# Two-layer graph attention over edges with normalisation and feed-forward

A Trainium2 kernel in raw Bass, and a series of changes to it. Each change is traced through the code, then its result is given.

The kernel runs five raw engine streams (SP, Pool, ACT, DVE and PE) through node and edge phases, and `end_phase` makes all five meet between phases. In an edge phase, 440 pairs of a 512-edge step and a 128-node window are handled in 55 chunks of 8, and tables such as `pair_tab` and `step_tab` tell the engines which step and window a pair uses. SP loads queries, edge features and index rows, ACT builds one-hot matrices, PE forms queries and sums per node in PSUM, and DVE computes scores, masks and running sums. The sums of one chunk overlap the scores of the next. Semaphores such as `q`, `score`, `landed` and `agg` order the engines, and `drain` orders instructions within an engine.

## The inputs

The reference program's inputs, by name, type and shape:

~~~text
x: float32 [6250, 256]
src: int32 [200000]
dst: int32 [200000]
edge_attr_64: float32 [200000, 64]
edge_weight: float32 [200000]
L0_gnn_W_edge: float32 [64, 64]
L0_gnn_W_n2m: float32 [128, 256]
L0_gnn_Wq: float32 [128, 128]
L0_gnn_bq: float32 [128]
L0_gnn_Wk: float32 [128, 128]
L0_gnn_bk: float32 [128]
L0_gnn_Wv: float32 [128, 128]
L0_gnn_bv: float32 [128]
L0_gnn_We: float32 [128, 64]
L0_gnn_Wskip: float32 [128, 128]
L0_gnn_bskip: float32 [128]
L0_gnn_Wbeta: float32 [1, 384]
L0_gnn_W_m2n: float32 [256, 128]
L1_gnn_wq: float32 [256, 256]
L1_gnn_bq: float32 [256]
L1_gnn_wk: float32 [256, 256]
L1_gnn_bk: float32 [256]
L1_gnn_wv: float32 [256, 256]
L1_gnn_bv: float32 [256]
L1_gnn_ws: float32 [256, 256]
L1_gnn_bs: float32 [256]
L1_gnn_we: float32 [1, 1]
L1_gnn_be: float32 [1]
L1_gnn_g1: float32 [256]
L1_gnn_b1: float32 [256]
L1_gnn_g2: float32 [256]
L1_gnn_b2: float32 [256]
L1_gnn_w_ff1: float32 [256, 512]
L1_gnn_b_ff1: float32 [512]
L1_gnn_w_ff2: float32 [512, 256]
L1_gnn_b_ff2: float32 [256]
~~~

## The kernel

This version passes the check below. Parts that the changes do not touch are left out, as marked.

~~~python
from contextlib import ExitStack
import numpy as np
import concourse.bass as bass
from concourse import mybir
F32, BF16, I32 = mybir.dt.float32, mybir.dt.bfloat16, mybir.dt.int32
ALU = mybir.AluOpType
ACT = mybir.ActivationFunctionType
ENGINE = mybir.EngineType
AX = mybir.AxisListType
P = 128
N, E, D = 6250, 200000, 256
DM, DR, HEADS = 128, 64, 4
OUTC = DM // HEADS
NW = -(-N // P)
NP = NW * P
JT = 4
SUPER = JT * P
NS = -(-E // SUPER)
EP = NS * SUPER
CH = 8
NI = CH * JT
NC = -(-(NS + NW - 1) // CH)
NPAIR = NC * CH
SG = -(-NS // P)
BIG = 1e30
PLACES = 4
ACCS = 4
OHS = 4
LEAD = 5
SUMMED = (((), (), (0,), (1, 2), (3,), (4, 5), (6,), (7,)),
          ((), (), (0,), (1,), (2, 3), (4,), (5, 6), (7,)))
ONE_HOTS = ((), (), (2, 3), (4,), (5, 6), (7,), (), ())
SLOTS = 2 * CH
NO_NODE = 1 << 20
BY_DVE = 2
U = 4
EPS = 1e-5
def after(eng, sem, value):
    if not (isinstance(value, int) and value <= 0):
        eng.wait_ge(sem, value)
def stand_by(eng, gate, sem, value):
    if isinstance(value, int):
        after(eng, sem, value)
    else:
        eng.wait_ge(sem, value)
        eng.sem_inc(gate, 1)
def build(nc, a, out):
    ctx = ExitStack()
    with ctx:
        def sb(name, shape, dt=F32):
            return ctx.enter_context(nc.sbuf_tensor(name, shape, dt))
        def sem(name):
            return ctx.enter_context(nc.semaphore(name))
        def dram(name, shape, dt=F32):
            return nc.dram_tensor(name, shape, dt, kind="Internal").ap()
# ... lines 56 to 70 left out
        sel_ht = {4: sb("sel_ht4", [4, P]), 1: sb("sel_ht1", [1, P])}
        minus_half = sb("minus_half", [P, 1])
        zero_rows = sb("zero_rows", [P, D + 1])
        w_n2m = sb("w_n2m", [P, 2, DM])
        w_qkvs = sb("w_qkvs", [P, 4 * DM])
        b_qkvs = sb("b_qkvs", [P, 4 * DM])
        w_edge = sb("w_edge", [DR, 2 * DR])
        w_et = sb("w_et", [DR, DM])
        w_c = sb("w_c", [P, 2 * DM])
        w_beta = sb("w_beta", [P, 3, DM])
        w_gate = sb("w_gate", [P, 2, DM])
        w_m2n = sb("w_m2n", [P, D])
        w_q1 = sb("w_q1", [P, 2, D])
        b_q1 = sb("b_q1", [P, 2])
        w_k1t = sb("w_k1t", [P, 2, D + 1])
# ... lines 86 to 92 left out
        BV, BS, G1, B1, G2, B2, BF2 = range(7)
        sched = sb("sched", [P, SG, 3], I32)
        sched_w = sb("sched_w", [P, SG, 3], I32)
        sched_f = sb("sched_f", [P, SG, 3])
        n_win = sb("n_win", [P, SG])
        d_win = sb("d_win", [P, SG])
        start = sb("start", [P, SG])
        base_tab = sb("base_tab", [P, NPAIR])
        node_tab = sb("node_tab", [P, NPAIR])
        keep_tab = sb("keep_tab", [P, NPAIR])
        pair_tab = sb("pair_tab", [1, NPAIR, 2], I32)
        land_tab = sb("land_tab", [1, NPAIR, 2], I32)
        slot_tab = sb("slot_tab", [1, NPAIR], I32)
        step_tab = sb("step_tab", [1, NPAIR], I32)
        start_tab = sb("start_tab", [1, SG * P], I32)
        src_all = sb("src_all", [P, NS * JT], I32)
        last_pair = sb("last_pair", [P, 4])
        last_int = sb("last_int", [1, P], I32)
        ps = ctx.enter_context(nc.psum_tensor("ps", [P, 8, 512], F32))
        idx = [sb(f"idx{b}", [P, CH, 3 * JT], I32) for b in range(2)]
        dst_row = [sb(f"dst_row{b}", [P, SUPER], I32) for b in range(PLACES)]
        ea = [sb(f"ea{b}", [P, SUPER]) for b in range(PLACES)]
        pair_no, t_of, w_of = [dst_row[b][:, 0:NPAIR].bitcast(F32) for b in range(3)]
        row_i, slot_i, even_i = (dst_row[3][0:1, 0:NPAIR], ea[0][0:1, 0:NPAIR].bitcast(I32),
                                 ea[1][0:1, 0:NPAIR].bitcast(I32))
        fresh, rest = ea[2][:, 0:NPAIR], ea[3][:, 0:NPAIR]
        ew = [i[:, :, 2 * JT:3 * JT].bitcast(F32) for i in idx]
        rows = sb("rows", [P, SLOTS * JT * (D + 1)])
        space = [rows[:, b * CH * JT * (D + 1):(b + 1) * CH * JT * (D + 1)] for b in range(2)]
        kv_rows = rows[:, 0:SLOTS * JT * D].rearrange("p (s j n) -> p s j n", s=SLOTS, j=JT)
        x1_rows = rows[:, :].rearrange("p (s j n) -> p s j n", s=SLOTS, j=JT)
        HB = SUPER // 2
        place = [sb(f"place{b}", [P, HB + 3 * (D + 1) // 2 + 1]) for b in range(PLACES)]
# ... lines 126 to 175 left out
        def norm_buffers():
            return [slot_buffers(n) for n in (6, 2, 1, 1)]
# ... lines 178 to 199 left out
        def end_phase(eng, n):
            eng.drain().then_inc(s_phase, 1)
            eng.wait_ge(s_phase, 5 * n)
        def held(ap, slot):
            return ap[:, bass.ds(slot, 1), :, :].rearrange("p o j n -> p (o j) n")
        def load_row(engine, ap, low=None, top=None, because=None):
            return nc.values_load_multi_w_load_instructions(ap, engines=[engine], min_val=low, max_val=top,
                                                            skip_runtime_bounds_check_because=because)[1]
        def load_slots(engine, c):
            return zip(range(CH * c, CH * c + CH),
                       load_row(engine, slot_tab[0:1, CH * c:CH * c + CH], 0, SLOTS - 1, "the table holds t & 15"))
        def window(ap, w):
            return ap[bass.ds(w, 1)].rearrange("o p c -> (o p) c")
        def node_rows(ap, w):
            return ap[bass.ds(w * P, P), :]
        def slots(name):
            return [sem(f"{name}{b}") for b in range(U)]
# ... lines 217 to 223 left out
        def turns(b):
            return -(-(NW - b) // U)
        def loaded2(b, k):
            return 48 * (turns(b) + k)
# ... lines 228 to 262 left out
        def chunks(eng, emit):
            emit(0, 0, True, False)
            for c in range(1, NC):
                emit(c, c % 2, True, True)
            emit(NC, NC % 2, False, True)
        def loads_done(L, c, st):
            return L.loads_before + 16 * (CH // PLACES * c + st // PLACES + 1)
        def more(c, st):
            return not (isinstance(c, int) and CH * c + st >= NPAIR)
        def pipeline(eng, *items):
# ... lines 273 to 283 left out
            for n in range(min(0, *lags), NW + max(lags)):
                step(n)
        def q_ps(L, b):
            if L.H == HEADS:
                return ps[:, 2 * b, :]
            return ps[:, 2 * b:2 * b + 2, :].rearrange("p k n -> p (k n)")
        def e_ps(b):
            return ps[:, 2 * b + 1, :]
        def agg_ps(L, b):
            return ps[:, 4 + b, 0:L.AW]
# ... lines 294 to 297 left out
        def _(sp):
            gate = sem("sp_gate")
            def wait(s, value):
                stand_by(sp, gate, s, value)
# ... lines 302 to 316 left out
            def n0_load(w, b, k):
                wait(n0["m"], w - U + 1)
                sp.dma_start(nx[b][:, :, :], a["xT"][:, :, bass.ds(w * P, P)]).then_inc(n0["load"][b], 16)
            def n0_store_q(w, b, k):
                wait(n0["kv"], w + 1)
                sp.dma_start(window(q0_d, w), nbig[b][:, 0:DM]).then_inc(n0["store"][b], 16)
            pipeline(sp, (n0_load, -3), (n0_store_q, 1))
            for b in range(U):
# ... lines 325 to 328 left out
            def edge_loads(L):
                s = L.s
                def free_idx(c):
                    wait(s["masked"], c - 1)
                def load_idx(c, par, steps):
                    for st in steps:
                        if st % 4 == 0:
                            g = CH * c + st
                            idx_steps.update(zip(range(g, g + 4), load_row(ENGINE.SP, step_tab[0:1, g:g + 4])))
                        wait(s_idx[st], 16 * c)
                        t = idx_steps.pop(CH * c + st)
                        sp.dma_start(idx[par][:, st, :], a["idx"][bass.ds(t, 1)].rearrange("o p c -> (o p) c"))\
                          .then_inc(s_idx[st], 16)
                def keep_idx(c, par):
                    for st in range(CH):
                        wait(s_idx[st], 16 * (c + 1))
                    sp.dma_start(window(idx_d, c), idx[par][:, :, :].rearrange("p s j -> p (s j)")).then_inc(s_kept, 16)
                def load_idx_chunk(c, par):
                    wait(s_idx[0], L.idx_before + 16 * c)
                    sp.dma_start(idx[par][:, :, :].rearrange("p s j -> p (s j)"), window(idx_d, c)).then_inc(s_idx[0], 16)
                landing, pair_rows, idx_steps = {}, {}, {}
                def load_pair(g, par, st):
                    place = st % PLACES
                    if g % 4 == 0:
                        four = load_row(ENGINE.SP, pair_tab[0:1, g:g + 4, :].rearrange("o g n -> o (g n)"))
                        both = load_row(ENGINE.SP, land_tab[0:1, g:g + 4, :].rearrange("o g n -> o (g n)"), 64, 64 * NS)
                        pair_rows.update((g + m, four[2 * m:2 * m + 2]) for m in range(4))
                        landing.update((g + m, both[2 * m:2 * m + 2]) for m in range(4))
                    w, te = pair_rows.pop(g)
                    b = place
                    sp.dma_start(L.qw[place], window(L.q_d, w))\
                      .then_inc(s["ld_q"][b], 16)
                    if L is L0:
                        sp.dma_start(ea[place][:, 0:HB], window(a["ea2"], te))\
                          .then_inc(s["ld_ea"][b], 16)
                def load_ahead(c, par, st):
                    g = CH * c + st
                    wait(s["q"], g - 1)
                    load_pair(g + 2, (par + (st + 2) // CH) % 2, (st + 2) % CH)
                def tell_landed(g):
                    even, odd = landing.pop(g)
                    sp.wait_ge(s["gathered"][0], even)
                    sp.wait_ge(s["gathered"][1], odd)
                    sp.sem_inc(s["landed"], 1)
                def emit(c, par, scores, sums):
                    if not scores:
                        return
                    last = isinstance(c, int) and c == NC - 1
# ... lines 377 to 403 left out
            def n1_load(w, b, k):
                wait(n1["x1"], w - U + 1)
                sp.dma_start(nacc[b][:, 0:L0.AW], window(acc0_d, sp.value_load(last_int[0:1, bass.ds(w, 1)]))).then_inc(n1["load"][b], 16)
                sp.dma_start(nxr[b][:, :], window(xr_d, w)).then_inc(n1["load"][b], 16)
                sp.dma_start(nrow[b][:, :], node_rows(a["x"], w)).then_inc(n1["load"][b], 16)
            def n1_store_x1(w, b, k):
                wait(n1["x1"], w + 1)
                sp.dma_start(node_rows(x1_d, w), nres[b][:, 0:D]).then_inc(n1["store"][b], 16)
            def n1_store_q(w, b, k):
                wait(n1["split"], w + 1)
                sp.dma_start(window(q1_d, w).rearrange("p (k n) -> p k n", k=3), nq[b][:, :, :])\
                  .then_inc(n1["store"][b], 16)
# ... lines 416 to 421 left out
            def n2_load(w, b, k):
                wait(n2["tp"], w - U + 1)
                wait(n2["skip"], w - U + 1)
                wait(n2["load"][b], loaded2(b, k))
                sp.dma_start(nacc[b][:, :], window(acc1_d, sp.value_load(last_int[0:1, bass.ds(w, 1)]))).then_inc(n2["load"][b], 16)
                sp.dma_start(nrow[b][:, :], node_rows(x1_d, w)).then_inc(n2["load"][b], 16)
            def n2_load_again(w, b, k):
                wait(roots2[2][0], w - U + 1)
                wait(n2["load"][b], loaded2(b, k) + 32)
                sp.dma_start(nagain[b][:, :], node_rows(x1_d, w)).then_inc(n2["load"][b], 16)
            def n2_store(w, b, k):
                wait(n2["res"], w + 1)
                sp.dma_start(node_rows(out, w), nres[b][:, 0:D]).then_inc(n2["store"][b], 16)
# ... lines 435 to 501 left out
                def stage(w, b, k):
                    pool.wait_ge(var_ready, w + 1)
                    pool.tensor_tensor(rstd[b][:, :], ve[b][:, :], minus_half[:, :], ALU.pow).then_inc(rstd_ready, 1)
# ... lines 505 to 507 left out
            def n1_split(w, b, k):
                pool.wait_ge(n1["low"], w + 1)
                pool.tensor_copy(nq[b][:, 1, :], nlow[b][:, :])
                pool.drain()
                pool.tensor_tensor(nq[b][:, 2, :], nlow[b][:, :], nq[b][:, 1, :], ALU.subtract).then_inc(n1["split"], 1)
# ... lines 513 to 518 left out
            def n2_skip(w, b, k):
                pool.wait_ge(n2["load"][b], loaded2(b, k) + 32)
                after(pool, roots2[0][0], w - U + 1)
                pool.tensor_tensor(nskip[b][:, :], nrow[b][:, :], rows1[:, BS, :], ALU.add).then_inc(n2["skip"], 1)
            def n2_x2_bias(w, b, k):
                pool.wait_ge(n2["x2"], w + 1)
                after(pool, roots2[1][0], w - U + 1)
                pool.tensor_tensor(nup[b][:, :], nx2[b][:, :], rows1[:, BF2, :], ALU.add).then_inc(n2["up"], 1)
            def n2_x1_bias(w, b, k):
                pool.wait_ge(n2["load"][b], loaded2(b, k + 1))
                pool.tensor_tensor(nagain[b][:, :], nagain[b][:, :], rows1[:, B2, :], ALU.add).then_inc(n2["end"], 1)
# ... lines 530 to 532 left out
        def _(act):
            gate = sem("act_gate")
            def wait(s, value):
                stand_by(act, gate, s, value)
            act.wait_ge(s_iota, 2)
            act.wait_ge(s_wcp, 1)
            act.activation(w_c[0:DR, 0:DM], ps[0:DR, 7, 0:DM], ACT.Copy)
            act.activation(w_c[DR:P, DM:2 * DM], ps[DR:P, 7, 0:DM], ACT.Copy).then_inc(s_wc, 1)
            def n0_messagesT(w, b, k):
                wait(n0["m"], w + 1)
                wait(n0["big"], w - U + 1)
                act.activation(nT[b][:, 0, :], ps[:, 2 * b, 0:P], ACT.Copy).then_inc(n0["mT"], 1)
            def n0_store_kv(w, b, k):
                wait(n0["kv"], w + 1)
                act.dma_start(node_rows(kv_d, w), nres[b][:, 0:2 * DM]).then_inc(n0["store"][b], 16)
                act.dma_start(window(xr_d, w), nxr[b][:, :]).then_inc(n0["store"][b], 16)
            pipeline(act, (n0_messagesT, 0), (n0_store_kv, 1))
            end_phase(act, 1)
            def edge(L):
                s = L.s
                step_of = {}
                def load_row_of(g):
                    if g >= NPAIR:
                        return
                    if g % 4 == 0:
                        step_of.update(zip(range(g, g + 4), load_row(ENGINE.Activation, step_tab[0:1, g:g + 4])))
                    if g % CH == 4:
                        wait(s["first"], g // CH + 1)
                    act.dma_start(dst_row[g % PLACES][:, :], a["dst_row"][bass.ds(step_of.pop(g), 1), :].partition_broadcast(P))\
                       .then_inc(s["ld_row"][g % PLACES], 16)
                def spread_nodes(c, st):
                    c, st = c + st // CH, st % CH
                    g = CH * c + st
                    wait(s["ld_row"][st % PLACES], loads_done(L, c, st))
                    wait(s["q"], g - PLACES + 1)
                    act.activation(L.oht[st % PLACES], dst_row[st % PLACES][:, :], ACT.Abs, scale=-1.0,
                                   bias=node_tab[:, bass.ds(g, 1)])
                def spread_nodes_end(c, st):
                    c, st = c + st // CH, st % CH
                    act.activation(L.oht[st % PLACES], L.oht[st % PLACES], ACT.Relu, scale=-1.0, bias=ones[:, 0:1])\
                       .then_inc(s["oht"], 1)
                    load_row_of(CH * c + st + 2)
                def edge_nodes(c, par, st, first=0):
                    for j in range(first, JT):
                        act.activation(oh[:, st % OHS, j, :], iota_row[:, :], ACT.Abs, scale=-1.0,
                                       bias=rel[par][:, st, j:j + 1])
                def weigh_nodes(par, st):
                    for j in range(BY_DVE, JT):
                        n, o = st * JT + j, oh[:, st % OHS, j, :]
                        i = act.activation(o, o, ACT.Relu, scale=prob_neg[par][:, n:n + 1], bias=prob[par][:, n, 0:1])
                    i.then_inc(s["msgp"], 1)
                def edge_nodes_end(first, count):
                    o = oh[:, first % OHS:first % OHS + count, :, :]
                    act.activation(o, o, ACT.Relu, scale=-1.0, bias=ones[:, 0:1])
                def messages(c, par, st):
                    wait(s["agg"], CH * c + st - OHS + 1)
                    act.activation(msg[st % OHS][:, :, :].rearrange("p j (h c) -> p j h c", h=HEADS)[:, :, :, OUTC],
                                   prob[par][:, st * JT:(st + 1) * JT, :], ACT.Copy).then_inc(s["msgp"], 1)
                def store(c, st):
                    g, b = CH * c + st, st % 2
                    after(act, s["acc"], g + 1)
                    after(act, s["stored"][b], 16 * (CH // 2 * c + st // 2))
                    act.dma_start(window(L.acc_d, g), acc[st % ACCS][:, 0:L.AW]).then_inc(s["stored"][b], 16)
                def emit(c, par, scores, sums):
                    past, pp = c - 1, 1 - par
                    one_hot = scores
                    if one_hot and not sums:
                        for g in range(2):
                            load_row_of(g)
                        for st in range(2):
                            spread_nodes(c, st)
                        act.drain()
                        for st in range(2):
                            spread_nodes_end(c, st)
                    if sums:
                        wait(s["turned"], past + 1)
                        act.activation(pen_r[0:L.R, 0:P], turn_ps[0:L.R, P:2 * P], ACT.Copy).then_inc(s["pens"], 1)
                        if not (isinstance(past, int) and past == 0):
                            for r in L.summed[CH - 2] + L.summed[CH - 1]:
                                store(past - 1, r)
                    if one_hot:
                        for st in (2, 3):
                            spread_nodes(c, st)
                        act.drain()
                        for st in (2, 3):
                            spread_nodes_end(c, st)
                    if sums and L is L0:
                        wait(s["agg"], CH * past - OHS + 2)
                        edge_nodes(past, pp, 0)
                        edge_nodes(past, pp, 1)
                        act.drain()
                        edge_nodes_end(0, 2)
# ... lines 625 to 634 left out
                    for st in range(2, CH):
# ... lines 636 to 641 left out
                        spreads = one_hot and more(c, st + 2)
                        if spreads:
                            spread_nodes(c, st + 2)
                        if spreads or weighed_here:
                            act.drain()
                        if spreads:
                            spread_nodes_end(c, st + 2)
                        for r in weighed_here:
                            weigh_nodes(pp, r)
                        ahead = ONE_HOTS[st] if sums and L is L0 else ()
                        for r in ahead:
                            wait(s["agg"], CH * past + r - OHS + 1)
                            edge_nodes(past, pp, r)
# ... lines 655 to 665 left out
            def n1_gate(w, b, k):
                wait(n1["z"], w + 1)
                act.activation(nz[b][:, 3:4], nz[b][:, 0:1], ACT.Exp, scale=-1.0).then_inc(n1["en"], 1)
            def n1_mixedT(w, b, k):
                wait(n1["tp"], w + 1)
                act.activation(nT[b][:, 0, :], ps[:, 2 * b, 0:P], ACT.Copy).then_inc(n1["tc"], 1)
            def n1_x1T(w, b, k):
                wait(n1["xt"], w + 1)
                act.activation(nT[b][:, 2:4, :], ps[:, 2 * b, 0:2 * P].rearrange("p (k n) -> p k n", k=2), ACT.Copy)\
                   .then_inc(n1["xc"], 1)
# ... lines 676 to 681 left out
            def n1_high(w, b, k):
                wait(n1["qk"], w + 1)
                act.activation(nq[b][:, 0, :], ps[:, 2 * b, 0:D + 1], ACT.Copy, scale=D ** -0.5).then_inc(n1["high"], 1)
            pipeline(act, (n1_high, 4), (n1_x1T, 3), (n1_qT, 3), (n1_mixedT, 1), (n1_gate, 0))
            end_phase(act, 3)
            edge(L1)
            end_phase(act, 4)
            def n2_T(w, b, k):
                wait(n2["tp"], w + 1)
                act.activation(nT[b][:, :, :], ps[:, 2 * b, :].rearrange("p (k n) -> p k n", k=4), ACT.Copy)\
                   .then_inc(n2["tc"], 1)
            def n2_x2T(w, b, k):
                wait(n2["xt"], w + 1)
                act.activation(nT[b][:, 0:2, :], ps[:, 2 * b, 0:2 * P].rearrange("p (k n) -> p k n", k=2), ACT.Copy)\
                   .then_inc(n2["xc"], 1)
# ... lines 697 to 704 left out
        def _(v):
# ... lines 706 to 749 left out
            v.drain()
            v.tensor_scalar(last_pair[:, 0:1], last_pair[:, 3:4], float(NPAIR), None, ALU.add)
            v.drain().then_inc(s_begun, 1)
            v.wait_ge(s_pairs, 2)
            v.tensor_copy(last_int[:, :], ps[0:1, 3, 0:P])
            v.drain().then_inc(s_tab, 1)
            v.wait_ge(s_iota, 2)
            t0, new = t_of[0:1, :], fresh[0:1, :]
            v.tensor_copy(step_tab[0:1, :], t0)
            v.tensor_scalar(pair_tab[0:1, :, 0], w_of[0:1, :], float(NW - 1), None, ALU.min)
            v.memset(fresh[0:1, 0:1], 0.0)
            v.tensor_tensor(fresh[0:1, 1:NPAIR], t_of[0:1, 1:NPAIR], t_of[0:1, 0:NPAIR - 1], ALU.is_equal)
            v.tensor_scalar(rest[0:1, :], t0, -1.0, float(NS), ALU.mult, ALU.add)
            v.tensor_copy(row_i, t0)
            v.drain()
            v.tensor_tensor(new, new, rest[0:1, :], ALU.mult)
            v.tensor_scalar(slot_i, row_i, SLOTS - 1, None, ALU.bitwise_and)
            v.tensor_scalar(even_i, row_i, 1, None, ALU.arith_shift_right)
            v.drain()
            v.tensor_tensor(pair_tab[0:1, :, 1], t0, new, ALU.add)
            v.tensor_copy(slot_tab[0:1, :], slot_i)
            v.tensor_scalar(land_tab[0:1, :, 0], even_i, 64.0, 64.0, ALU.mult, ALU.add)
            v.tensor_scalar(row_i, row_i, 1.0, None, ALU.add)
            v.drain()
            v.tensor_scalar(row_i, row_i, 1, None, ALU.arith_shift_right)
            v.drain()
            v.tensor_scalar(land_tab[0:1, :, 1], row_i, 64.0, 64.0, ALU.mult, ALU.max)
            v.drain()
            v.wait_ge(s_w, 16 * N_WEIGHTS)
            v.tensor_tensor(w_gate[:, 0, :], w_beta[:, 0, :], w_beta[:, 2, :], ALU.add)
            v.tensor_tensor(w_gate[:, 1, :], w_beta[:, 1, :], w_beta[:, 2, :], ALU.subtract)
            v.tensor_scalar(b_qkvs[:, 0:DM], b_qkvs[:, 0:DM], OUTC ** -0.5, None, ALU.mult)
# ... lines 782 to 792 left out
            def edge(L):
                s, H, R = L.s, L.H, L.R
                slot = {}
                def first_node(c, par):
                    v.wait_ge(s["ld_row"][0], loads_done(L, c, 0))
                    v.tensor_tensor(rel_first[par][0:H, :], dst_row[0][0:H, 0:1], base_tab[0:H, bass.ds(CH * c, 1)],
                                    ALU.subtract).then_inc(s["first"], 1)
                def add_edges(c, par, st):
                    b = st % 2
# ... lines 802 to 806 left out
                def products(c, par, st):
                    v.wait_ge(s["q"], CH * c + st + 1)
                    half = prod[:, :, st % 2 * DM:(st % 2 + 1) * DM]
                    v.tensor_tensor(half, held(kv_rows, slot[CH * c + st])[:, :, 0:DM],
                                    q_ps(L, st % 2).rearrange("p (j n) -> p j n", j=JT), ALU.mult)
                def scores_of(c, par, st):
                    v.tensor_reduce(score[par][:, st * JT:(st + 1) * JT, :],
                                    prod[:, :, st % 2 * DM:(st % 2 + 1) * DM]
                                    .rearrange("p j (h n) -> p j h n", h=HEADS), AX.X, ALU.add)\
                     .then_inc(s["score"], 1)
                def dots(c, par, st):
                    g, b = CH * c + st, st % 2
                    x1 = held(x1_rows, slot.pop(g))
                    v.wait_ge(s["landed"], g + 1)
                    v.wait_ge(s["q"], g + 1)
                    for j in range(JT):
                        i = v.scalar_tensor_tensor(
                            out=prod[:, j, :], in0=x1[:, j, 0:D], scalar=1.0, in1=q_ps(L, b)[:, j * D:(j + 1) * D],
                            op0=ALU.mult, op1=ALU.mult, accum_out=score[par][:, st * JT + j, 0:1])
                    i.then_inc(s["score"], 1)
                def mask(c, par):
                    for st in range(CH if L is L0 else 1):
                        v.wait_ge(L.idx_sem[st], L.idx_before + 16 * (c + 1))
                    dst = idx[par][:, :, 0:JT]
                    before = idx[par][:, :, JT:2 * JT]
                    relc = rel[par][:, :, :]
                    flat = relc.rearrange("p s j -> p (s j)")
                    after(v, s["agg"], CH * (c - 1))
                    v.tensor_tensor(relc, dst, base_tab[:, bass.ds(CH * c, CH)].unsqueeze(2).to_broadcast([P, CH, JT]),
                                    ALU.subtract)
                    v.tensor_tensor(same[:, :].rearrange("p (s j) -> p s j", j=JT), dst, before, ALU.is_equal)
                    yield
                    after(v, s["turned"], c)
                    v.tensor_scalar(pen[:, :, 0:H], same[:, :].unsqueeze(2).to_broadcast([P, NI, H]), -1.0, BIG,
                                    ALU.add, ALU.mult)
                    v.tensor_scalar(inside[:, :], flat, 0.0, None, ALU.is_ge)
                    yield
                    v.scalar_tensor_tensor(inside[:, :], flat, float(P), inside[:, :], ALU.is_lt, ALU.mult)
                    yield
                    v.tensor_scalar(outside[:, :], inside[:, :], -1.0, BIG, ALU.add, ALU.mult)
# ... lines 847 to 906 left out
                def shrink_first(c):
                    v.wait_ge(s["shrink"], c + 1)
                    v.scalar_tensor_tensor(shrink_d[0:H, 0:H], ident[0:H, 0:H], shrink[0:H, 0:1], ident[0:H, 0:H],
                                           ALU.mult, ALU.subtract).then_inc(s["so_in"], 1)
# ... lines 911 to 931 left out
                def accumulate(c, st):
                    g, b = CH * c + st, st % 2
                    old = acc_scaled if st == 0 else acc[(st - 1) % ACCS]
                    v.wait_ge(s["agg"], g + 1)
                    after(v, s["stored"][b], 16 * (CH // 2 * c + st // 2 - ACCS // 2 + 1))
                    v.scalar_tensor_tensor(acc[st % ACCS][:, 0:L.AW], old[:, 0:L.AW], keep_tab[:, bass.ds(g, 1)], agg_ps(L, b),
                                           ALU.mult, ALU.add).then_inc(s["acc"], 1)
                def emit(c, par, scores, sums):
# ... lines 940 to 951 left out
                    def sum_and_scan_tiles(c, par):
                        if L is L0 and not (isinstance(c, int) and c == 0):
                            accumulate(c - 1, CH - 1)
                        scan_tiles(c, par)
                    parts = iter((sum_and_scan_tiles, scan_ends, scan_carried, subtract))
                    for st in range(CH):
                        if sums and st == 0 and L is L1:
                            next(parts)(past, pp)
                        if scores:
                            if L is L0:
                                if st > 0:
                                    scores_of(c, par, st - 1)
                                products(c, par, st)
                            else:
                                dots(c, par, st)
                        if sums and st == 2 and L is L0:
                            shrink_first(past)
                        if sums and st < 2 and not (st == 0 and L is L1):
                            next(parts)(past, pp)
                        if scores and L is L0 and st + 1 < CH:
                            if not sums or st >= 2:
                                v.drain()
# ... lines 974 to 982 left out
                        if st == 5 and more(c + 1, 0):
                            slot.update(load_slots(ENGINE.DVE, c + 1))
                        if st >= 2:
                            next(masking, None)
                        if sums and st == 2:
                            shrink_sums(past)
                        for m, r in enumerate(L.summed[st - 1] if sums and st else ()):
                            if m:
                                v.drain()
                            accumulate(past, r)
                        v.drain()
                    if scores and L is L0:
                        scores_of(c, par, CH - 1)
                    if not scores:
                        accumulate(past, CH - 1)
                    v.drain()
                chunks(v, emit)
            edge(L0)
            end_phase(v, 2)
# ... lines 1002 to 1009 left out
            def normal(out_, h, w, b, norm):
                _, rstd_ready, _, mv, _, rstd = norm
                v.wait_ge(rstd_ready, w + 1)
                return v.tensor_scalar(out_, h, mv[b][:, 0:1], rstd[b][:, 0:1], ALU.subtract, ALU.mult)
            def heads(ap):
                return ap.rearrange("p (h c) -> p h c", h=HEADS)
# ... lines 1016 to 1021 left out
                def gate_sum(m, part, z):
                    return v.tensor_tensor_reduce(out=mixed[b], in0=part, in1=w_gate[:, m, :], scale=1.0, scalar=z,
                                                  op0=ALU.mult, op1=ALU.add, accum_out=nz[b][:, m:m + 1])
# ... lines 1025 to 1042 left out
            def n1_residual(w, b, k):
                v.wait_ge(n1["y"], w + 1)
                v.tensor_tensor(nh[b][:, :], nrow[b][:, :], ps[:, 2 * b + 1, 0:D], ALU.add)
                yield from moments(nh[b][:, :], b, roots1[0])
            def n1_norm(w, b, k):
                after(v, n1["store"][b], 32 * k)
                normal(nres[b][:, 0:D], nh[b][:, :], w, b, roots1[0]).then_inc(n1["x1"], 1)
                yield
            def n1_low(w, b, k):
# ... lines 1052 to 1060 left out
            def n2_weights(w, b, k):
                v.wait_ge(n2["load"][b], loaded2(b, k) + 32)
                v.tensor_scalar(nden[b][:, 0:1], nacc[b][:, D:D + 1], 1e-12, None, ALU.max)
                yield
                v.reciprocal(nden[b][:, 1:2], nden[b][:, 0:1])
# ... lines 1066 to 1071 left out
            def n2_attended(w, b, k):
                v.wait_ge(n2["lin"], w + 1)
                v.tensor_tensor(natt[b][:, :], nskip[b][:, :], ps[:, 2 * b + 1, 0:D], ALU.add)
                yield from moments(natt[b][:, :], b, roots2[0])
# ... lines 1076 to 1082 left out
            def n2_forward(w, b, k):
                v.wait_ge(n2["f"], w + 1)
                v.wait_ge(n2["up"], w + 1)
                v.tensor_tensor(nffn[b][:, :], nup[b][:, :], ps[:, 2 * b, 0:D], ALU.add)
                yield from moments(nffn[b][:, :], b, roots2[1])
# ... lines 1088 to 1095 left out
            def n2_norm3(w, b, k):
                after(v, n2["store"][b], 16 * k)
                normal(nres[b][:, 0:D], nend[b][:, :], w, b, roots2[2]).then_inc(n2["res"], 1)
                yield
            pipeline(v, [(n2_forward, 4), (n2_mean, 0), (n2_norm1, 2), (n2_norm2, 5), (n2_norm3, 6), (n2_weights, -1), (n2_attended, 1)])
        @block.tensor
        def _(pe):
            gate = sem("pe_gate")
            def mm(out_, lhsT, rhs, first=True, last=True):
                return pe.matmul(out_, lhsT=lhsT, rhs=rhs, start=first, stop=last)
            pe.wait_ge(s_cst, 2)
# ... lines 1107 to 1112 left out
            for gcol in range(SG):
                mm(ps[0:1, 4, gcol * P:(gcol + 1) * P], start[:, gcol:gcol + 1], ident[:, :])
            for bank, part in ((1, begun), (2, stepped)):
                for gcol in range(SG):
                    i = mm(ps[:, bank, 0:NPAIR], ones[:, :], part[:, gcol, :], gcol == 0, gcol == SG - 1)
            i.then_inc(s_pairs, 1)
            pe.wait_ge(s_w, 16 * N_WEIGHTS)
            mm(ps[:, 7, 0:DM], w_edge[:, :], w_et[:, :]).then_inc(s_wcp, 1)
            pe.wait_ge(s_begun, 2)
            mm(ps[0:1, 3, 0:P], last_pair[:, 0:1], ident[:, :]).then_inc(s_pairs, 1)
            pe.wait_ge(s_tab, 1)
            pe.wait_ge(s_wc, 1)
            def n0_messages(w, b, k):
                pe.wait_ge(n0["load"][b], 16 * (k + 1))
                after(pe, n0["mT"], w - U + 1)
                for m in range(2):
                    i = mm(ps[:, 2 * b, 0:P], w_n2m[:, m, :], nx[b][:, m, :], m == 0, m == 1)
                i.then_inc(n0["m"], 1)
            def n0_project(w, b, k):
                pe.wait_ge(n0["mT"], w + 1)
                after(pe, n0["kv"], w - U + 1)
                mm(ps[:, 2 * b + 1, :], nT[b][:, 0, :], w_qkvs[:, :]).then_inc(n0["big"], 1)
            pipeline(pe, (n0_messages, 0), (n0_project, 1))
            end_phase(pe, 1)
            def edge(L):
                s, H, R = L.s, L.H, L.R
                slot = {}
                def edge_keys(c, st):
                    c, st = c + st // CH, st % CH
                    g, b = CH * c + st, st % 2
                    if L is L0:
                        after(pe, s["added"], g - 1)
                        pe.wait_ge(s["ld_ea"][st % PLACES], loads_done(L, c, st))
                        for j in range(JT // 2):
                            i = mm(e_ps(b)[:, 2 * j * DM:2 * (j + 1) * DM], ea[st % PLACES][:, j * P:(j + 1) * P], w_c[:, :])
                        i.then_inc(s["e"], 1)
                def queries_ready(c, st):
                    pe.wait_ge(s["ld_q"][st % PLACES], loads_done(L, c, st))
                    pe.wait_ge(s["oht"], CH * c + st + 1)
                def queries(c, par, st):
                    c, st = c + st // CH, st % CH
                    g, b = CH * c + st, st % 2
                    after(pe, s["score"], g - 1)
                    queries_ready(c, st)
                    for j in range(JT):
# ... lines 1158 to 1177 left out
                def arrange(c):
                    stand_by(pe, gate, s["ends"], c + 1)
                    mm(arr_ps[0:H, :], sel_h[H][0:R, :], spread[0:R, :, :].rearrange("p m n -> p (m n)"))\
                        .then_inc(s["arranged"], 1)
                def carry_back(c):
                    stand_by(pe, gate, s["carries"], c + 1)
                    mm(back_ps[0:R, :], sel_ht[H][0:H, 0:R], carry[0:H, :, :].rearrange("p m n -> p (m n)"))\
                        .then_inc(s["spreadback"], 1)
                def turn_back(c):
                    stand_by(pe, gate, s["full"], c + 1)
                    pe.transpose(turn_ps[:, 2 * P:2 * P + R], full[0:R, :], ident[0:R, 0:R]).then_inc(s["fullT"], 1)
                def shrink_first(c):
                    stand_by(pe, gate, s["so_in"], c + 1)
                    mm(so_ps[:, 0:H], first_oh[0:H, :], shrink_d[0:H, 0:H]).then_inc(s["so"], 1)
                def back(c, par, st):
                    g, b = CH * c + st, st % 2
# ... lines 1194 to 1199 left out
                    i.then_inc(s["agg"], 1)
                def emit(c, par, scores, sums):
                    past, pp = c - 1, 1 - par
                    if not sums:
# ... lines 1204 to 1250 left out
            def n1_mixedT(w, b, k):
                pe.wait_ge(n1["mix"], w + 1)
                pe.transpose(ps[:, 2 * b, 0:P], nbig[b][:, DM:2 * DM], ident[:, :]).then_inc(n1["tp"], 1)
            def n1_out(w, b, k):
                pe.wait_ge(n1["tc"], w + 1)
                mm(ps[:, 2 * b + 1, 0:D], nT[b][:, 0, :], w_m2n[:, :]).then_inc(n1["y"], 1)
            def n1_x1T(w, b, k):
                pe.wait_ge(n1["x1"], w + 1)
                for m in range(2):
                    i = pe.transpose(ps[:, 2 * b, m * P:(m + 1) * P], nres[b][:, m * P:(m + 1) * P], ident[:, :])
                i.then_inc(n1["xt"], 1)
# ... lines 1262 to 1306 left out
N_WEIGHTS = 17
def kernel(x, src, dst, edge_attr_64, edge_weight, **w):
    import concourse.bacc as bacc
    from concourse.bass_utils import run_bass_kernel_spmd
    def arr(v):
        return np.asarray(v)
    def halves(m):
        m = arr(m)
        return m.reshape(-1, P, m.shape[1]).transpose(1, 0, 2)
    x, src, dst = arr(x), arr(src), arr(dst)
    xp = np.zeros((NP, D), x.dtype)
    xp[:N] = x
    def padded(v, fill):
        p = np.full((EP,) + v.shape[1:], fill, v.dtype)
        p[:E] = v
        return p
    def tiles(v):
        return v.reshape(NS, JT, P).transpose(0, 2, 1)
# ... lines 1325 to 1331 left out
    sched[:, 2] = -1
    lasts = [min(SUPER * (t + 1), E) - 1 for t in range(NS)]
    sched[:NS, 0] = dst[::SUPER]
    sched[:NS, 1] = dst[lasts]
    sched[1:NS, 2] = dst[lasts[:-1]]
    sched = sched.reshape(SG, P, 3).transpose(1, 0, 2)
    k1t = np.concatenate([arr(w["L1_gnn_wk"]).T, arr(w["L1_gnn_bk"])[:, None]], axis=1)
    arrays = {
        "xT": xp.T.reshape(2, P, NP).transpose(1, 0, 2), "x": xp, "idx": idx, "src": tiles(padded(src, 0)).transpose(1, 0, 2).reshape(P, NS * JT), "dst_row": dstp.reshape(NS, SUPER),
        "ea2": np.concatenate([padded(arr(edge_attr_64), 0).reshape(NS, 2, 2, P, DR).transpose(0, 2, 4, 1, 3).reshape(NS, P, 2 * P),
                               np.zeros((1, P, 2 * P), np.float32)]),
        "sched": sched,
        "w_n2m": halves(arr(w["L0_gnn_W_n2m"]).T),
        "w_qkvs": np.concatenate([arr(w["L0_gnn_" + n]).T for n in ("Wq", "Wk", "Wv", "Wskip")], axis=1),
        "b_qkvs": np.concatenate([arr(w["L0_gnn_" + n]) for n in ("bq", "bk", "bv", "bskip")])[None],
        "w_edge": np.concatenate([arr(w["L0_gnn_W_edge"])] * 2, axis=1), "w_et": arr(w["L0_gnn_We"]).T, "w_beta": arr(w["L0_gnn_Wbeta"]),
        "w_m2n": arr(w["L0_gnn_W_m2n"]).T, "w_q1": halves(w["L1_gnn_wq"]),
        "b_q1": arr(w["L1_gnn_bq"]).reshape(2, P).T, "w_k1t": halves(k1t), "w_v1": halves(w["L1_gnn_wv"]),
        "w_s1": halves(w["L1_gnn_ws"]), "w_f1": halves(w["L1_gnn_w_ff1"]), "b_f1": arr(w["L1_gnn_b_ff1"]).reshape(4, P).T,
        "w_f2": halves(w["L1_gnn_w_ff2"]),
        "rows1": np.concatenate([arr(w["L1_gnn_" + n]) for n in ("bv", "bs", "g1", "b1", "g2", "b2", "b_ff2")])[None],
        "we_be": np.concatenate([arr(w["L1_gnn_we"]).reshape(-1), arr(w["L1_gnn_be"])])[None],
    }
    arrays = {n: np.ascontiguousarray(v) for n, v in arrays.items()}
    nc = bacc.Bacc("TRN2", target_bir_lowering=False, num_devices=1, dynamic_dma_scratch_size=32768)
    aps = {n: nc.dram_tensor("in_" + n, v.shape, mybir.dt.from_np(v.dtype), kind="ExternalInput").ap()
           for n, v in arrays.items()}
    out = nc.dram_tensor("out", (NP, D), F32, kind="ExternalOutput").ap()
# ... lines 1360 to 1363 left out
~~~

## The check

Each version is built for the chip and then run in the instruction-level simulator with its race detector on. The run must end, and the outputs must be finite and agree with the reference within bounds. A version can fail by a data race (a PSUM bank conflict among them), a semaphore race, a deadlock, NaN or inf, wrong values, a read of memory that it has not written, or a refusal by the build. The simulator fills memory that was never written with NaN and refuses most reads of bytes that still belong to an earlier tile.

## Change 1, to the kernel above

~~~diff
--- before.py
+++ after.py
@@ -74,9 +74,9 @@
         w_n2m = sb("w_n2m", [P, 2, DM])
         w_qkvs = sb("w_qkvs", [P, 4 * DM])
         b_qkvs = sb("b_qkvs", [P, 4 * DM])
-        w_edge = sb("w_edge", [DR, 2 * DR])
+        w_edge = sb("w_edge", [DR, DR])
         w_et = sb("w_et", [DR, DM])
-        w_c = sb("w_c", [P, 2 * DM])
+        w_c = sb("w_c", [P, DM])
         w_beta = sb("w_beta", [P, 3, DM])
         w_gate = sb("w_gate", [P, 2, DM])
         w_m2n = sb("w_m2n", [P, D])
@@ -359,7 +359,7 @@
                     sp.dma_start(L.qw[place], window(L.q_d, w))\
                       .then_inc(s["ld_q"][b], 16)
                     if L is L0:
-                        sp.dma_start(ea[place][:, 0:HB], window(a["ea2"], te))\
+                        sp.dma_start(ea[place][0:DR, :], a["eaT"][:, bass.ds(te * SUPER, SUPER)])\
                           .then_inc(s["ld_ea"][b], 16)
                 def load_ahead(c, par, st):
                     g = CH * c + st
@@ -536,8 +536,7 @@
                 stand_by(act, gate, s, value)
             act.wait_ge(s_iota, 2)
             act.wait_ge(s_wcp, 1)
-            act.activation(w_c[0:DR, 0:DM], ps[0:DR, 7, 0:DM], ACT.Copy)
-            act.activation(w_c[DR:P, DM:2 * DM], ps[DR:P, 7, 0:DM], ACT.Copy).then_inc(s_wc, 1)
+            act.activation(w_c[0:DR, :], ps[0:DR, 7, 0:DM], ACT.Copy).then_inc(s_wc, 1)
             def n0_messagesT(w, b, k):
                 wait(n0["m"], w + 1)
                 wait(n0["big"], w - U + 1)
@@ -814,16 +813,15 @@
                                     prod[:, :, st % 2 * DM:(st % 2 + 1) * DM]
                                     .rearrange("p j (h n) -> p j h n", h=HEADS), AX.X, ALU.add)\
                      .then_inc(s["score"], 1)
-                def dots(c, par, st):
+                def node_products(c, par, st):
                     g, b = CH * c + st, st % 2
-                    x1 = held(x1_rows, slot.pop(g))
                     v.wait_ge(s["landed"], g + 1)
                     v.wait_ge(s["q"], g + 1)
-                    for j in range(JT):
-                        i = v.scalar_tensor_tensor(
-                            out=prod[:, j, :], in0=x1[:, j, 0:D], scalar=1.0, in1=q_ps(L, b)[:, j * D:(j + 1) * D],
-                            op0=ALU.mult, op1=ALU.mult, accum_out=score[par][:, st * JT + j, 0:1])
-                    i.then_inc(s["score"], 1)
+                    v.tensor_tensor(prod[:, :, :], held(x1_rows, slot.pop(g))[:, :, 0:D],
+                                    q_ps(L, b).rearrange("p (j n) -> p j n", j=JT), ALU.mult)
+                def node_scores(c, par, st):
+                    v.tensor_reduce(score[par][:, st * JT:(st + 1) * JT, 0], prod[:, :, :], AX.X, ALU.add)\
+                     .then_inc(s["score"], 1)
                 def mask(c, par):
                     for st in range(CH if L is L0 else 1):
                         v.wait_ge(L.idx_sem[st], L.idx_before + 16 * (c + 1))
@@ -963,7 +961,9 @@
                                     scores_of(c, par, st - 1)
                                 products(c, par, st)
                             else:
-                                dots(c, par, st)
+                                if st > 0:
+                                    node_scores(c, par, st - 1)
+                                node_products(c, par, st)
                         if sums and st == 2 and L is L0:
                             shrink_first(past)
                         if sums and st < 2 and not (st == 0 and L is L1):
@@ -991,8 +991,8 @@
                                 v.drain()
                             accumulate(past, r)
                         v.drain()
-                    if scores and L is L0:
-                        scores_of(c, par, CH - 1)
+                    if scores:
+                        (scores_of if L is L0 else node_scores)(c, par, CH - 1)
                     if not scores:
                         accumulate(past, CH - 1)
                     v.drain()
@@ -1117,7 +1117,7 @@
                     i = mm(ps[:, bank, 0:NPAIR], ones[:, :], part[:, gcol, :], gcol == 0, gcol == SG - 1)
             i.then_inc(s_pairs, 1)
             pe.wait_ge(s_w, 16 * N_WEIGHTS)
-            mm(ps[:, 7, 0:DM], w_edge[:, :], w_et[:, :]).then_inc(s_wcp, 1)
+            mm(ps[0:DR, 7, 0:DM], w_edge[:, :], w_et[:, :]).then_inc(s_wcp, 1)
             pe.wait_ge(s_begun, 2)
             mm(ps[0:1, 3, 0:P], last_pair[:, 0:1], ident[:, :]).then_inc(s_pairs, 1)
             pe.wait_ge(s_tab, 1)
@@ -1143,8 +1143,8 @@
                     if L is L0:
                         after(pe, s["added"], g - 1)
                         pe.wait_ge(s["ld_ea"][st % PLACES], loads_done(L, c, st))
-                        for j in range(JT // 2):
-                            i = mm(e_ps(b)[:, 2 * j * DM:2 * (j + 1) * DM], ea[st % PLACES][:, j * P:(j + 1) * P], w_c[:, :])
+                        for j in range(JT):
+                            i = mm(e_ps(b)[:, j * DM:(j + 1) * DM], ea[st % PLACES][:, j * P:(j + 1) * P], w_c[:, :])
                         i.then_inc(s["e"], 1)
                 def queries_ready(c, st):
                     pe.wait_ge(s["ld_q"][st % PLACES], loads_done(L, c, st))
@@ -1338,13 +1338,12 @@
     k1t = np.concatenate([arr(w["L1_gnn_wk"]).T, arr(w["L1_gnn_bk"])[:, None]], axis=1)
     arrays = {
         "xT": xp.T.reshape(2, P, NP).transpose(1, 0, 2), "x": xp, "idx": idx, "src": tiles(padded(src, 0)).transpose(1, 0, 2).reshape(P, NS * JT), "dst_row": dstp.reshape(NS, SUPER),
-        "ea2": np.concatenate([padded(arr(edge_attr_64), 0).reshape(NS, 2, 2, P, DR).transpose(0, 2, 4, 1, 3).reshape(NS, P, 2 * P),
-                               np.zeros((1, P, 2 * P), np.float32)]),
+        "eaT": np.concatenate([padded(arr(edge_attr_64), 0).T, np.zeros((DR, SUPER), np.float32)], axis=1),
         "sched": sched,
         "w_n2m": halves(arr(w["L0_gnn_W_n2m"]).T),
         "w_qkvs": np.concatenate([arr(w["L0_gnn_" + n]).T for n in ("Wq", "Wk", "Wv", "Wskip")], axis=1),
         "b_qkvs": np.concatenate([arr(w["L0_gnn_" + n]) for n in ("bq", "bk", "bv", "bskip")])[None],
-        "w_edge": np.concatenate([arr(w["L0_gnn_W_edge"])] * 2, axis=1), "w_et": arr(w["L0_gnn_We"]).T, "w_beta": arr(w["L0_gnn_Wbeta"]),
+        "w_edge": arr(w["L0_gnn_W_edge"]), "w_et": arr(w["L0_gnn_We"]).T, "w_beta": arr(w["L0_gnn_Wbeta"]),
         "w_m2n": arr(w["L0_gnn_W_m2n"]).T, "w_q1": halves(w["L1_gnn_wq"]),
         "b_q1": arr(w["L1_gnn_bq"]).reshape(2, P).T, "w_k1t": halves(k1t), "w_v1": halves(w["L1_gnn_wv"]),
         "w_s1": halves(w["L1_gnn_ws"]), "w_f1": halves(w["L1_gnn_w_ff1"]), "b_f1": arr(w["L1_gnn_b_ff1"]).reshape(4, P).T,
~~~

The change stores edge features as 64-row tiles in `ea`, multiplied by a single-copy `w_c` in four matmuls, and replaces `dots` with `node_products` and a one-step-later `node_scores`. Two things are to be checked: whether rows `DR:P` of `ea` and `w_c` add exactly zero in `edge_keys`, and whether `node_scores` has finished reading `prod` before the next `node_products` overwrites it.

`edge_keys` still contracts all 128 partitions, `ea[st % PLACES][:, j * P:(j + 1) * P]` against `w_c[:, :]`. Rows `DR:P` of the first 128 columns of `w_c` were an off-diagonal block, zero in any correct paired product, and the new copy writes only `w_c[0:DR, :]`. The load writes only `ea[place][0:DR, :]`. What its other rows hold is set outside the printed lines, and the second place decides without it.

In layer 1, step `st` issues `node_scores(c, par, st - 1)`, which reads all of `prod`, and then `node_products(c, par, st)`, which writes all of `prod`. The `v.drain()` that closes a step stands before this pair. Between the two are only the waits on `landed` and `q`.

`landed` follows the gathers. For pair g, `queries` waits `after(pe, s["score"], g - 1)`, which covers reductions 0 to g - 2, while the reduction of pair g - 1 is increment g. The Trainium skill's VectorE page lets an instruction that is not held start before earlier ones finish, and both start at partition 0. The write to `prod` is unordered against the reduction's read.

Verdict: it fails with a data race.

Result: the version failed with a data race.

~~~text
RaceCondition: Single-core race (core 0)
WRITE(prod) without proper synchronization with prior op READ(prod) which is DVE instruction #5050, but this WRITE is only synchronized with DVE instructions through #5049.
Prior Instruction I-96479 : DVE TensorReduce out=[dt.float32@score0_set:[[128, 128], [4, 4]]] in=[dt.float32@prod_set:[[1024, 128], [256, 4], [1, 256]]] op=AluOpType.add axis=AxisListType.X  update:S[l1_score]++1
Current Instruction I-96482 : DVE TensorTensor out=[dt.float32@prod_set:[[1024, 128], [1, 1024]]] in=[dt.float32@rows_set:R[DVE_tmp_96487][[16448, 128], [257, 4], [1, 256]], dt.float32@ps_set+1024:[[4096, 128], [1, 1024]]] op=AluOpType.mult 
~~~

## Change 2, to the kernel above

This one passes the check and is taken as given; later changes start from it.

~~~diff
--- before.py
+++ after.py
@@ -74,9 +74,9 @@
         w_n2m = sb("w_n2m", [P, 2, DM])
         w_qkvs = sb("w_qkvs", [P, 4 * DM])
         b_qkvs = sb("b_qkvs", [P, 4 * DM])
-        w_edge = sb("w_edge", [DR, 2 * DR])
+        w_edge = sb("w_edge", [DR, DR])
         w_et = sb("w_et", [DR, DM])
-        w_c = sb("w_c", [P, 2 * DM])
+        w_c = sb("w_c", [P, DM])
         w_beta = sb("w_beta", [P, 3, DM])
         w_gate = sb("w_gate", [P, 2, DM])
         w_m2n = sb("w_m2n", [P, D])
@@ -359,7 +359,7 @@
                     sp.dma_start(L.qw[place], window(L.q_d, w))\
                       .then_inc(s["ld_q"][b], 16)
                     if L is L0:
-                        sp.dma_start(ea[place][:, 0:HB], window(a["ea2"], te))\
+                        sp.dma_start(ea[place][0:DR, :], a["eaT"][:, bass.ds(te * SUPER, SUPER)])\
                           .then_inc(s["ld_ea"][b], 16)
                 def load_ahead(c, par, st):
                     g = CH * c + st
@@ -536,8 +536,7 @@
                 stand_by(act, gate, s, value)
             act.wait_ge(s_iota, 2)
             act.wait_ge(s_wcp, 1)
-            act.activation(w_c[0:DR, 0:DM], ps[0:DR, 7, 0:DM], ACT.Copy)
-            act.activation(w_c[DR:P, DM:2 * DM], ps[DR:P, 7, 0:DM], ACT.Copy).then_inc(s_wc, 1)
+            act.activation(w_c[0:DR, :], ps[0:DR, 7, 0:DM], ACT.Copy).then_inc(s_wc, 1)
             def n0_messagesT(w, b, k):
                 wait(n0["m"], w + 1)
                 wait(n0["big"], w - U + 1)
@@ -1117,7 +1116,7 @@
                     i = mm(ps[:, bank, 0:NPAIR], ones[:, :], part[:, gcol, :], gcol == 0, gcol == SG - 1)
             i.then_inc(s_pairs, 1)
             pe.wait_ge(s_w, 16 * N_WEIGHTS)
-            mm(ps[:, 7, 0:DM], w_edge[:, :], w_et[:, :]).then_inc(s_wcp, 1)
+            mm(ps[0:DR, 7, 0:DM], w_edge[:, :], w_et[:, :]).then_inc(s_wcp, 1)
             pe.wait_ge(s_begun, 2)
             mm(ps[0:1, 3, 0:P], last_pair[:, 0:1], ident[:, :]).then_inc(s_pairs, 1)
             pe.wait_ge(s_tab, 1)
@@ -1143,8 +1142,8 @@
                     if L is L0:
                         after(pe, s["added"], g - 1)
                         pe.wait_ge(s["ld_ea"][st % PLACES], loads_done(L, c, st))
-                        for j in range(JT // 2):
-                            i = mm(e_ps(b)[:, 2 * j * DM:2 * (j + 1) * DM], ea[st % PLACES][:, j * P:(j + 1) * P], w_c[:, :])
+                        for j in range(JT):
+                            i = mm(e_ps(b)[:, j * DM:(j + 1) * DM], ea[st % PLACES][:, j * P:(j + 1) * P], w_c[:, :])
                         i.then_inc(s["e"], 1)
                 def queries_ready(c, st):
                     pe.wait_ge(s["ld_q"][st % PLACES], loads_done(L, c, st))
@@ -1338,13 +1337,12 @@
     k1t = np.concatenate([arr(w["L1_gnn_wk"]).T, arr(w["L1_gnn_bk"])[:, None]], axis=1)
     arrays = {
         "xT": xp.T.reshape(2, P, NP).transpose(1, 0, 2), "x": xp, "idx": idx, "src": tiles(padded(src, 0)).transpose(1, 0, 2).reshape(P, NS * JT), "dst_row": dstp.reshape(NS, SUPER),
-        "ea2": np.concatenate([padded(arr(edge_attr_64), 0).reshape(NS, 2, 2, P, DR).transpose(0, 2, 4, 1, 3).reshape(NS, P, 2 * P),
-                               np.zeros((1, P, 2 * P), np.float32)]),
+        "eaT": np.concatenate([padded(arr(edge_attr_64), 0).T, np.zeros((DR, SUPER), np.float32)], axis=1),
         "sched": sched,
         "w_n2m": halves(arr(w["L0_gnn_W_n2m"]).T),
         "w_qkvs": np.concatenate([arr(w["L0_gnn_" + n]).T for n in ("Wq", "Wk", "Wv", "Wskip")], axis=1),
         "b_qkvs": np.concatenate([arr(w["L0_gnn_" + n]) for n in ("bq", "bk", "bv", "bskip")])[None],
-        "w_edge": np.concatenate([arr(w["L0_gnn_W_edge"])] * 2, axis=1), "w_et": arr(w["L0_gnn_We"]).T, "w_beta": arr(w["L0_gnn_Wbeta"]),
+        "w_edge": arr(w["L0_gnn_W_edge"]), "w_et": arr(w["L0_gnn_We"]).T, "w_beta": arr(w["L0_gnn_Wbeta"]),
         "w_m2n": arr(w["L0_gnn_W_m2n"]).T, "w_q1": halves(w["L1_gnn_wq"]),
         "b_q1": arr(w["L1_gnn_bq"]).reshape(2, P).T, "w_k1t": halves(k1t), "w_v1": halves(w["L1_gnn_wv"]),
         "w_s1": halves(w["L1_gnn_ws"]), "w_f1": halves(w["L1_gnn_w_ff1"]), "b_f1": arr(w["L1_gnn_b_ff1"]).reshape(4, P).T,
~~~

## Change 3, on top of change 2

~~~diff
--- before.py
+++ after.py
@@ -111,7 +111,9 @@
         ps = ctx.enter_context(nc.psum_tensor("ps", [P, 8, 512], F32))
         idx = [sb(f"idx{b}", [P, CH, 3 * JT], I32) for b in range(2)]
         dst_row = [sb(f"dst_row{b}", [P, SUPER], I32) for b in range(PLACES)]
-        ea = [sb(f"ea{b}", [P, SUPER]) for b in range(PLACES)]
+        ea_space = sb("ea", [P, PLACES * SUPER])
+        ea = [ea_space[:, b * SUPER:(b + 1) * SUPER] for b in range(PLACES)]
+        node_prod = [ea_space[:, b * JT * D:(b + 1) * JT * D].rearrange("p (j n) -> p j n", j=JT) for b in range(2)]
         pair_no, t_of, w_of = [dst_row[b][:, 0:NPAIR].bitcast(F32) for b in range(3)]
         row_i, slot_i, even_i = (dst_row[3][0:1, 0:NPAIR], ea[0][0:1, 0:NPAIR].bitcast(I32),
                                  ea[1][0:1, 0:NPAIR].bitcast(I32))
@@ -813,16 +815,15 @@
                                     prod[:, :, st % 2 * DM:(st % 2 + 1) * DM]
                                     .rearrange("p j (h n) -> p j h n", h=HEADS), AX.X, ALU.add)\
                      .then_inc(s["score"], 1)
-                def dots(c, par, st):
+                def node_products(c, par, st):
                     g, b = CH * c + st, st % 2
-                    x1 = held(x1_rows, slot.pop(g))
                     v.wait_ge(s["landed"], g + 1)
                     v.wait_ge(s["q"], g + 1)
-                    for j in range(JT):
-                        i = v.scalar_tensor_tensor(
-                            out=prod[:, j, :], in0=x1[:, j, 0:D], scalar=1.0, in1=q_ps(L, b)[:, j * D:(j + 1) * D],
-                            op0=ALU.mult, op1=ALU.mult, accum_out=score[par][:, st * JT + j, 0:1])
-                    i.then_inc(s["score"], 1)
+                    v.tensor_tensor(node_prod[b], held(x1_rows, slot.pop(g))[:, :, 0:D],
+                                    q_ps(L, b).rearrange("p (j n) -> p j n", j=JT), ALU.mult)
+                def node_scores(c, par, st):
+                    v.tensor_reduce(score[par][:, st * JT:(st + 1) * JT, 0], node_prod[st % 2], AX.X, ALU.add)\
+                     .then_inc(s["score"], 1)
                 def mask(c, par):
                     for st in range(CH if L is L0 else 1):
                         v.wait_ge(L.idx_sem[st], L.idx_before + 16 * (c + 1))
@@ -962,7 +963,9 @@
                                     scores_of(c, par, st - 1)
                                 products(c, par, st)
                             else:
-                                dots(c, par, st)
+                                if st > 0:
+                                    node_scores(c, par, st - 1)
+                                node_products(c, par, st)
                         if sums and st == 2 and L is L0:
                             shrink_first(past)
                         if sums and st < 2 and not (st == 0 and L is L1):
@@ -990,8 +993,8 @@
                                 v.drain()
                             accumulate(past, r)
                         v.drain()
-                    if scores and L is L0:
-                        scores_of(c, par, CH - 1)
+                    if scores:
+                        (scores_of if L is L0 else node_scores)(c, par, CH - 1)
                     if not scores:
                         accumulate(past, CH - 1)
                     v.drain()
~~~

The change replaces `dots` with `node_products` and a one-step-later `node_scores`, passing products through two `node_prod` buffers laid over the joined `ea` tiles. Two things are to be checked: whether nothing else reads or writes `ea_space` while layer 1 uses `node_prod`, and whether the later `s["score"]` increment still guards the `q_ps` banks and held rows without a circular wait.

`ea_space` has 4 * 512 = 2048 words per partition, and each `node_prod` takes 4 * 256 = 1024, so the two halves do not overlap. The load into `ea[place]` and the matmuls of `edge_keys` both stand under `if L is L0:`, and the views `fresh`, `rest`, `slot_i` and `even_i` serve the table set-up. PE waits for `ld_ea` before each read and drains in `end_phase`, which all five engines pass before layer 1.

Inside layer 1, step `st` writes half `st % 2` while `node_scores` reads the other half. That half is written again one step later, behind the closing `v.drain()`. A chunk has 8 steps and ends with a drain, so the alternation carries over.

`node_products` of pair g is drained before `node_scores` of pair g raises `score`, so each increment proves that its banks and held rows have been read. `queries` for pair g reuses the banks of pair g - 2 and waits for g - 1 increments, pairs 0 to g - 2. DVE issues increment g before waiting for that pair's `q`, so these waits form no circle; layer 0 already raises `score` at the same late point of `emit`, with `scores_of`.

Verdict: it passes the check.

Result: the version passed the check.

## Change 4, on top of change 2

~~~diff
--- before.py
+++ after.py
@@ -332,11 +332,8 @@
                     wait(s["masked"], c - 1)
                 def load_idx(c, par, steps):
                     for st in steps:
-                        if st % 4 == 0:
-                            g = CH * c + st
-                            idx_steps.update(zip(range(g, g + 4), load_row(ENGINE.SP, step_tab[0:1, g:g + 4])))
                         wait(s_idx[st], 16 * c)
-                        t = idx_steps.pop(CH * c + st)
+                        t = sp.value_load(pair_tab[0:1, CH * c + st, 0:1])
                         sp.dma_start(idx[par][:, st, :], a["idx"][bass.ds(t, 1)].rearrange("o p c -> (o p) c"))\
                           .then_inc(s_idx[st], 16)
                 def keep_idx(c, par):
~~~

The change makes `load_idx` read its step number with one `sp.value_load` from column 0 of `pair_tab` per step, instead of four at a time from `step_tab`. Two things are to be checked: whether column 0 of `pair_tab` holds the step number by which `a["idx"]` is indexed, and whether that column is completely written before the first `sp.value_load` reads it.

Column 0 of `pair_tab` is written by `v.tensor_scalar(pair_tab[0:1, :, 0], w_of[0:1, :], float(NW - 1), None, ALU.min)`: the window number, capped at 48. The step number `t0` goes to `step_tab`. `load_pair` agrees, since it unpacks `w, te = pair_rows.pop(g)` and uses `w` in `window(L.q_d, w)`. `load_idx` therefore indexes `a["idx"]`, which was addressed by step, with a window. Every pair of window 0 fetches index row 0, and steps up to 390 fetch rows no higher than 48.

Column 0 is written by the instruction right after the copy into `step_tab`, with no signal between them, so any signal covering one covers the other. The read is complete and in bounds, and `s_idx` still rises by 16 per load.

`mask` subtracts `base_tab` of the pair from these foreign destinations, and `edge_nodes` places sums by the resulting `rel`, while `dst_row`, `ea` and the queries still belong to the right pair. `keep_idx` stores the same rows in `idx_d` for layer 1. Edges are masked, weighted and summed under other edges' nodes in both layers.

Verdict: it gives wrong values.

Result: the version gave wrong values.

~~~text
output 0 (6250, 256): relative error 2.694e-01 (under 2e-2 is asked for); farthest at (4724, 213): -1.39339280128479 for 1.1590807437896729
~~~
